# A change to a kernel

A Trainium2 kernel in raw Bass. Each change is traced through the code before it is run; then its result is given, and at the end why.

## The inputs

From the reference program:

~~~python
kernel_name = 'mk_conv_seq_d2_conv_nchw512_r2_df1198'
~~~

The reference program's inputs, by name, type and shape:

~~~text
x: float32 [4, 256, 32, 32]
L0_conv_wq: float32 [256, 256]
L0_conv_wk: float32 [256, 256]
L0_conv_wv: float32 [256, 256]
L0_conv_dw_kernel: float32 [768, 1, 5, 5]
L0_conv_pw_kernel: float32 [768, 8, 1, 1]
L0_conv_proj_kernel: float32 [256, 512, 1, 1]
L0_conv_bn_gamma: float32 [256]
L0_conv_bn_beta: float32 [256]
L0_conv_bn_mean: float32 [256]
L0_conv_bn_var: float32 [256]
L1_conv_f_w: float32 [256, 256]
L1_conv_f_b: float32 [256]
L1_conv_g_w: float32 [256, 256]
L1_conv_g_b: float32 [256]
L1_conv_h_w: float32 [256, 256]
L1_conv_h_b: float32 [256]
L1_conv_o_w: float32 [256, 256]
L1_conv_o_b: float32 [256]
~~~

## The kernel

This version passes the check below. Parts that the changes do not touch are left out, as marked.

~~~python
from contextlib import ExitStack
import numpy as np
import concourse.bass as bass
from concourse import mybir
ALU = mybir.AluOpType
ACT = mybir.ActivationFunctionType
AX = mybir.AxisListType
F32 = mybir.dt.float32
F32R = mybir.dt.float32r
P = 128
B = 4
C = 256
SIDE = 32
N = SIDE * SIDE
CK = C // P
HALF = N // 2
NB = N // P
D = 8
HEADS = C // D
HPT = P // D
TILES = 3 * CK
TAPS = 5
PAD = TAPS // 2
ROW = SIDE + PAD
IMG = (SIDE + 2 * PAD) * ROW + PAD
IMG += -IMG % 4
KV0 = PAD * ROW
RB = -(-SIDE * ROW // P)
SCW = P + 1
SDW = P + HPT
ATT_EPS = 1e-15
BN_EPS = 1e-5
NORM_EPS = 1e-5
NTAPS = TAPS * TAPS
CONV_STEPS = TILES * NTAPS
A_BANKS = 4
D_BANKS = 2
A_RAW, A_KVT, A_PWQ, A_PWKV, A_TR, A_HT = 2 * TILES, RB, 2 * CK, NB, 2 * CK, NB // 2
D_SC, D_OUT, D_PROJ, D_FG = 1, NB, 2 * CK, 4 * CK
A_FIRST = A_RAW + A_KVT + A_TR
A_BODY = A_FIRST + A_PWQ + A_PWKV + A_TR + A_HT
D_FIRST = D_SC + D_OUT
D_BODY = 2 * D_FIRST + D_PROJ + D_FG
def conv_seq_kernel(nc, x, wqkv, dw, pw, proj, bn, fgw, hw, ow, l1b, masks, out):
    with ExitStack() as ctx:
        def sb(name, shape, dt=F32):
            return ctx.enter_context(nc.sbuf_tensor(name, shape, dt))
        def sem(name):
            return ctx.enter_context(nc.semaphore(name))
        x_in = sb("x_in", [P, CK, N])
        hi = sb("hi", [P, CK, N], F32R)
        lo = sb("lo", [P, CK, N], F32R)
        raw = sb("raw", [P, TILES, IMG])
        conv = sb("conv", [P, TILES, N])
        qp = sb("qp", [P, 4, N])
        kv = sb("kv", [P, RB * C + NB * C])
        vt = sb("vt", [P, RB, CK, SCW + 1])
        sd = sb("sd", [P, CK, SDW])
# ... lines 59 to 70 left out
        dw_sb = sb("dw_sb", [P, TILES, NTAPS])
# ... lines 72 to 76 left out
        ident = mask_sb[:, 0:P]
# ... lines 78 to 80 left out
        ot = kv[:, RB * C:].rearrange("p (j c) -> p j c", c=C)
        pt = kv[:, 0:NB * HALF].rearrange("p (j q) -> p j q", q=HALF)
        ht = oc[:, 2:4, :].rearrange("p a (j c) -> p (a j) c", c=C)
        nf = qp[:, 0:CK, :]
        raw_img = raw[:, :, 0:(SIDE + 2 * PAD) * ROW].rearrange("p t (y x) -> p t y x", x=ROW)
        wqkv_st = conv[:, 0:2, :].rearrange("p a n -> p (a n)")[:, 0:CK * TILES * P].rearrange(
            "p (k m) -> p k m", k=CK)
# ... lines 88 to 93 left out
        neg_max, row_sum, row_rcp = (small[:, i, :] for i in (5, 6, 7))
# ... lines 95 to 99 left out
        ps = ctx.enter_context(nc.psum_tensor("ps", [P, 8, 512], F32))
        acc = ps[:, 6:8, :].rearrange("p a n -> p (a n)").rearrange("p (y x) -> p y x", x=SIDE)
# ... lines 102 to 106 left out
        prep_dve = sem("prep_dve")
# ... lines 108 to 111 left out
        a_full = sem("a_full")
        a_free = sem("a_free")
        d_full = sem("d_full")
        d_free = sem("d_free")
        conv_dve = sem("conv_dve")
        dve_step = sem("dve_step")
        res_biased = sem("res_biased")
        var_ready = sem("var_ready")
        rstd_ready = sem("rstd_ready")
# ... lines 121 to 128 left out
        p_ready = sem("p_ready")
        t_full = sem("t_full")
# ... lines 131 to 133 left out
        STEPS_OUT = 2 * NB
        STEPS_BODY = 2 * STEPS_OUT + 2
        PREP_STEPS = 4
        def a_base(b):
            return A_FIRST + A_BODY * b
        def d_base(b):
            return D_FIRST + D_BODY * b
        def a_offsets(with_next):
            o, at = {}, 0
            for name, n in (("pwq", A_PWQ), ("pwkv", A_PWKV), ("raw", A_RAW * with_next), ("kvt", A_KVT * with_next),
                            ("tr_pw", A_TR), ("tr_raw", A_TR * with_next), ("ht", A_HT)):
                o[name] = at
                at += n
            return o
        def d_offsets(with_next):
            o, at = {}, 0
            for name, n in (("sc_pw", D_SC), ("out_pw", D_OUT), ("sc_raw", D_SC * with_next),
                            ("out_raw", D_OUT * with_next), ("proj", D_PROJ), ("fg", D_FG)):
                o[name] = at
                at += n
            return o
        FIRST_A = {"raw": 0, "kvt": A_RAW, "tr_raw": A_RAW + A_KVT}
        FIRST_D = {"sc_raw": 0, "out_raw": D_SC}
        def a_bank(slot):
            return ps[:, slot % A_BANKS, :]
        def d_bank(slot):
            return ps[:, 4 + slot % D_BANKS, :]
        print('left', nc.sbuf_bytes_remaining)
        block = ctx.enter_context(nc.Block())
        @block.sync
        def _(sp):
            def load_x(b):
                sp.dma_start(x_in[:], x[b]).then_inc(x_loaded, 16)
            def load_residual(b):
                sp.dma_start(x1[:], x[b]).then_inc(res_loaded, 16)
            def body(b, with_next):
                if with_next:
                    sp.wait_ge(lo_ready, 2 * (b + 1))
                    load_x(b + 1)
                for q in range(2):
                    cols = slice(q * HALF, (q + 1) * HALF)
                    sp.wait_ge(pv_free, 4 * b + 2 * (q + 1))
                    sp.dma_start(out[b][:, :, cols], x1[:, :, cols]).then_inc(stored, 16)
                sp.wait_ge(stored, 32 * (b + 1))
                if with_next:
                    load_residual(b + 1)
            sp.dma_start(wqkv_st, wqkv).then_inc(w_loaded, 16)
            load_x(0)
            sp.dma_start(mask_sb[:], masks).then_inc(w_loaded, 16)
            sp.dma_start(dw_sb[:], dw).then_inc(w_loaded, 16)
            sp.dma_start(bn_sb[:], bn).then_inc(w_loaded, 16)
            sp.dma_start(l1b_sb[:], l1b).then_inc(w_loaded, 16)
            sp.dma_start(fg_st, fgw).then_inc(w_loaded, 16)
            sp.dma_start(hw_st, hw).then_inc(w_loaded, 16)
            sp.dma_start(ow_st, ow).then_inc(w_loaded, 16)
            sp.dma_start(pw_sb[:], pw).then_inc(w_loaded, 16)
            sp.dma_start(proj_sb[:], proj).then_inc(w_loaded, 16)
            load_residual(0)
            with sp.Fori(0, B - 1) as b:
                body(b, True)
            body(B - 1, False)
        @block.tensor
        def _(pe):
            def wait_slot(free, count, banks):
                if not isinstance(count, int) or count >= banks:
                    pe.wait_ge(free, count - banks + 1)
            def split_product(dst, terms):
                n = 3 * len(terms)
                k = 0
                for lh, ll, rh, rl in terms:
                    for l, r in ((lh, rh), (lh, rl), (ll, rh)):
                        mm = pe.matmul(dst, l, r, start=(k == 0), stop=(k == n - 1))
                        k += 1
                return mm
            def raw_qkv(b, base, slot):
                for u in range(A_RAW):
                    t, h = u // 2, u % 2
                    if u < 2:
                        pe.wait_ge(lo_ready, 2 * b + h + 1)
                    wait_slot(a_free, base + u, A_BANKS)
                    cols = slice(h * HALF, (h + 1) * HALF)
                    split_product(a_bank(slot + u), [
                        (wqkv_hi[:, k, t * P:(t + 1) * P], wqkv_lo[:, k, t * P:(t + 1) * P],
                         hi[:, k, cols], lo[:, k, cols]) for k in range(CK)]).then_inc(a_full, 1)
            def kv_transposes(b, base, slot, raw_done):
                pe.wait_ge(a_free, raw_done)
                for j in range(A_KVT):
                    wait_slot(a_free, base + j, A_BANKS)
                    n = min(P, IMG - KV0 - j * P)
                    for t in range(CK, TILES):
                        c0 = (t - CK) * P
                        mm = pe.transpose(a_bank(slot + j)[0:n, c0:c0 + P],
                                          raw[:, t, KV0 + j * P:KV0 + j * P + n], ident)
                    mm.then_inc(a_full, 1)
            def scores(base, slot, kv_done, blocks):
                pe.wait_ge(a_free, kv_done)
                wait_slot(d_free, base, D_BANKS)
                dst = d_bank(slot)
                for h in range(CK):
                    for j in range(blocks):
                        mm = pe.matmul(dst[:, h * C:h * C + SCW], kt[:, j, h * P:(h + 1) * P],
                                       vt[:, j, h, 0:SCW], start=(j == 0), stop=(j == blocks - 1))
                mm.then_inc(d_full, 1)
            def outputs(base, slot, q0):
                pe.wait_ge(d_free, base)
                for j in range(D_OUT):
                    wait_slot(d_free, base + j, D_BANKS)
                    dst = d_bank(slot + j)
                    for h in range(CK):
                        mm = pe.matmul(dst[:, h * SDW:(h + 1) * SDW], qp[:, q0 + h, j * P:(j + 1) * P],
                                       sd[:, h, :], start=True, stop=True)
                    mm.then_inc(d_full, 1)
            def out_transposes(base, slot, out_done):
                for u in range(A_TR):
                    t, h = u // 2, u % 2
                    pe.wait_ge(d_free, out_done)
                    wait_slot(a_free, base + u, A_BANKS)
                    for i in range(4):
                        mm = pe.transpose(a_bank(slot + u)[:, i * P:(i + 1) * P],
                                          ot[:, 4 * h + i, t * P:(t + 1) * P], ident)
                    mm.then_inc(a_full, 1)
# ... lines 255 to 267 left out
            def p_transposes(b, i):
                pe.wait_ge(p_ready, 8 * b + i + 1)
                for u in range(2):
                    if i > 0:
                        pe.wait_ge(t_free, 16 * b + 2 * (i - 1) + u + 1)
                    if i == NB // 2:
                        pe.wait_ge(pv_free, 4 * b + u + 1)
                    for j in range(4):
                        key = (4 * u + j) * P
                        mm = pe.transpose(ps[:, 4 + u, j * P:(j + 1) * P], qp[:, i % 4, key:key + P], ident)
                    mm.then_inc(t_full, 1)
            def values(b, q):
                pe.wait_ge(t_free, 16 * b + 8 * (q + 1))
                for c in range(CK):
                    for j in range(NB):
                        mm = pe.matmul(ps[:, 4 + c, :], ht[:, j, c * P:(c + 1) * P], pt[:, j, :],
                                       start=(j == 0), stop=(j == NB - 1))
                    mm.then_inc(pv_full, 1)
            def body(b, with_next):
                ao, do = a_offsets(with_next), d_offsets(with_next)
                a0, d0 = a_base(b), d_base(b)
                for u in range(A_PWQ):
                    t, h = u // 2, u % 2
                    pe.wait_ge(conv_dve, CONV_STEPS * b + NTAPS * (t + 1))
                    wait_slot(a_free, a0 + u, A_BANKS)
                    pe.matmul(a_bank(u), pw_sb[:, t, :], conv[:, t, h * HALF:(h + 1) * HALF],
                              start=True, stop=True).then_inc(a_full, 1)
                pe.wait_ge(conv_dve, CONV_STEPS * (b + 1))
                for j in range(A_PWKV):
                    u = ao["pwkv"] + j
                    wait_slot(a_free, a0 + u, A_BANKS)
                    for t in range(CK, TILES):
                        c0 = (t - CK) * P
                        mm = pe.matmul(a_bank(u)[:, c0:c0 + P], conv[:, t, j * P:(j + 1) * P], pw_sb[:, t, :],
                                       start=True, stop=True)
                    mm.then_inc(a_full, 1)
                if with_next:
                    raw_qkv(b + 1, a0 + ao["raw"], ao["raw"])
                scores(d0, 0, a0 + ao["pwkv"] + A_PWKV, NB)
                if with_next:
                    kv_transposes(b + 1, a0 + ao["kvt"], ao["kvt"], a0 + ao["kvt"])
                outputs(d0 + do["out_pw"], do["out_pw"], CK)
                if with_next:
                    scores(d0 + do["sc_raw"], do["sc_raw"], a0 + ao["kvt"] + A_KVT, RB)
                out_transposes(a0 + ao["tr_pw"], ao["tr_pw"], d0 + do["out_pw"] + D_OUT)
                if with_next:
                    outputs(d0 + do["out_raw"], do["out_raw"], 0)
                pe.wait_ge(a_free, a0 + ao["tr_pw"] + A_TR)
                for u in range(D_PROJ):
                    c, h = u // 2, u % 2
                    s = do["proj"] + u
                    wait_slot(d_free, d0 + s, D_BANKS)
                    for k in range(2 * CK):
                        mm = pe.matmul(d_bank(s), proj_sb[:, k, c * P:(c + 1) * P],
                                       oc[:, k, h * HALF:(h + 1) * HALF], start=(k == 0), stop=(k == 2 * CK - 1))
                    mm.then_inc(d_full, 1)
                if with_next:
                    out_transposes(a0 + ao["tr_raw"], ao["tr_raw"], d0 + do["out_raw"] + D_OUT)
# ... lines 326 to 357 left out
            for m in range(CK):
                for k in range(CK):
                    mm = pe.matmul(ps[:, 6, m * C:(m + 1) * C], hw_st[:, k, m * P:(m + 1) * P], ow_st[:, k, :],
                                   start=(k == 0), stop=(k == CK - 1))
            mm.then_inc(prep_pe, 1)
            for m in range(CK):
                for k in range(CK):
                    mm = pe.matmul(ps[:, 7, m:m + 1], ow_st[:, k, m * P:(m + 1) * P], h_b[:, k:k + 1],
                                   start=(k == 0), stop=(k == CK - 1))
            mm.then_inc(prep_pe, 1)
            pe.wait_ge(prep_dve, 2)
            raw_qkv(0, FIRST_A["raw"], 0)
            kv_transposes(0, FIRST_A["kvt"], FIRST_A["kvt"], A_RAW)
            scores(FIRST_D["sc_raw"], 0, A_RAW + A_KVT, RB)
            outputs(FIRST_D["out_raw"], FIRST_D["out_raw"], 0)
            out_transposes(FIRST_A["tr_raw"], FIRST_A["tr_raw"], D_FIRST)
            pe.wait_ge(a_free, A_FIRST)
            with pe.Fori(0, B - 1) as b:
                body(b, True)
            body(B - 1, False)
        @block.scalar
        def _(act):
            def split_x(b):
                act.wait_ge(x_loaded, 16 * (b + 1))
                for h in range(2):
                    cols = slice(h * HALF, (h + 1) * HALF)
                    act.activation(hi[:, :, cols], x_in[:, :, cols], ACT.Copy).then_inc(hi_ready, 1)
            def raw_qkv(base, slot):
                for u in range(A_RAW):
                    t, h = u // 2, u % 2
                    act.wait_ge(a_full, base + u + 1)
                    src = a_bank(slot + u)
                    if t < CK:
                        act.activation(qp[:, t, h * HALF:(h + 1) * HALF], src, ACT.Relu)
                    y0 = PAD + h * SIDE // 2
                    act.copy(raw_img[:, t, y0:y0 + SIDE // 2, PAD:PAD + SIDE],
                             src.rearrange("p (y x) -> p y x", x=SIDE)).then_inc(a_free, 1)
            def keys_values(base, slot, units, used):
                if used is not None:
                    act.wait_ge(d_full, used)
                for j in range(units):
                    act.wait_ge(a_full, base + j + 1)
                    src = a_bank(slot + j)
                    act.activation(kt[:, j, :], src[:, 0:C], ACT.Relu)
                    act.copy(vt[:, j, :, 0:P], src[:, C:2 * C].rearrange("p (h d) -> p h d", h=CK)).then_inc(a_free, 1)
            def out_transposes(base, slot, o0):
                for u in range(A_TR):
                    t, h = u // 2, u % 2
                    act.wait_ge(a_full, base + u + 1)
                    act.copy(oc[:, o0 + t, h * HALF:(h + 1) * HALF], a_bank(slot + u)).then_inc(a_free, 1)
            def body(b, with_next):
                ao, do = a_offsets(with_next), d_offsets(with_next)
                a0, d0 = a_base(b), d_base(b)
                if with_next:
                    split_x(b + 1)
                for u in range(A_PWQ):
                    t, h = u // 2, u % 2
                    act.wait_ge(a_full, a0 + u + 1)
                    act.activation(qp[:, CK + t, h * HALF:(h + 1) * HALF], a_bank(u), ACT.Relu).then_inc(a_free, 1)
                keys_values(a0 + ao["pwkv"], ao["pwkv"], A_PWKV, None)
                act.wait_ge(res_loaded, 16 * (b + 1))
                for k in range(CK):
                    mm = act.activation(x1[:, k, :], x1[:, k, :], ACT.Identity, bias=bn_shift[:, k:k + 1])
                mm.then_inc(res_biased, 1)
                if with_next:
                    raw_qkv(a0 + ao["raw"], ao["raw"])
                    keys_values(a0 + ao["kvt"], ao["kvt"], A_KVT, d0 + do["sc_pw"] + D_SC)
                out_transposes(a0 + ao["tr_pw"], ao["tr_pw"], CK)
                if with_next:
                    act.wait_ge(d_full, d0 + do["proj"] + D_PROJ)
                    out_transposes(a0 + ao["tr_raw"], ao["tr_raw"], 0)
                for u in range(A_HT):
                    s = ao["ht"] + u
                    act.wait_ge(a_full, a0 + s + 1)
                    act.copy(ht[:, 2 * u:2 * u + 2, :],
                             a_bank(s).rearrange("p (i c) -> p i c", i=2)).then_inc(a_free, 1)
                act.wait_ge(norm_ready, b + 1)
                act.activation(hi[:], nf, ACT.Copy).then_inc(norm_hi, 1)
                for u in range(D_FG):
                    w, c, h = u // 4, (u // 2) % 2, u % 2
                    act.wait_ge(d_full, d0 + do["fg"] + u + 1)
                    act.activation((f_hi, g_hi)[w][:, c, h * HALF:(h + 1) * HALF], d_bank(do["fg"] + u),
                                   ACT.Identity, bias=(f_b, g_b)[w][:, c:c + 1]).then_inc(fg_hi_ready, 1)
                def exps(i):
                    act.wait_ge(max_ready, 8 * b + i + 1)
                    if i >= 4:
                        act.wait_ge(t_full, 16 * b + 2 * (i - 4) + 2)
                    pair = 2 * (i % 2)
                    act.activation(qp[:, i % 4, :], ps[:, pair:pair + 2, :].rearrange("p a n -> p (a n)"), ACT.Exp,
                                   bias=neg_max[:, i:i + 1], accum_out=row_sum[:, i:i + 1]).then_inc(exp_done, 1)
                def normalise(i):
                    act.wait_ge(exp_done, 8 * b + i + 1)
                    act.wait_ge(rcp_ready, 8 * b + i + 1)
                    act.mul(qp[:, i % 4, :], qp[:, i % 4, :], row_rcp[:, i:i + 1]).then_inc(p_ready, 1)
                def transposed(i):
                    for u in range(2):
                        act.wait_ge(t_full, 16 * b + 2 * i + u + 1)
                        if i == NB // 2 and u == 0:
                            act.wait_ge(pv_full, 4 * b + 2)
                        q = (i % 4) * P
                        act.copy(pt[:, 4 * u:4 * u + 4, q:q + P],
                                 ps[:, 4 + u, :].rearrange("p (j q) -> p j q", j=4)).then_inc(t_free, 1)
                for i in range(NB + 2):
                    if i < NB:
                        exps(i)
                    if 1 <= i <= NB:
                        normalise(i - 1)
                    if i >= 2:
                        transposed(i - 2)
            act.wait_ge(w_loaded, 160)
            act.activation(wqkv_hi[:], wqkv_st, ACT.Copy).then_inc(prep_act, 1)
            act.activation(fg_hi[:], fg_st, ACT.Copy).then_inc(prep_act, 1)
            split_x(0)
            act.wait_ge(prep_pe, 1)
            act.copy(oh_w[:], ps[:, 6, :].rearrange("p (k m) -> p k m", k=CK)).then_inc(prep_act, 1)
            act.wait_ge(prep_pool, 1)
            raw_qkv(FIRST_A["raw"], 0)
            keys_values(FIRST_A["kvt"], FIRST_A["kvt"], A_KVT, None)
            out_transposes(FIRST_A["tr_raw"], FIRST_A["tr_raw"], 0)
            act.wait_ge(prep_dve, 3)
            with act.Fori(0, B - 1) as b:
                act.wait_ge(conv_dve, CONV_STEPS * (b + 1))
                body(b, True)
            body(B - 1, False)
        @block.vector
        def _(dve):
            def tap(out_ap, t, i, prev, eng):
                dy, dx = divmod(i, TAPS)
                src = raw_img_tap(t, dy, dx)
                w = dw_sb[:, t, i:i + 1]
                if i == 0:
                    return eng.tensor_scalar(out_ap, src, w, None, ALU.mult)
                return eng.scalar_tensor_tensor(out_ap, src, w, prev, ALU.mult, ALU.add)
            def conv_taps(b, r0, c0, first, last):
                for n in range(first, min(last, CONV_STEPS)):
                    t, i = n // NTAPS, n % NTAPS
                    if i == 0:
                        dve.wait_ge(a_free, r0 + 2 * (t + 1))
                    if n > 0:
                        dve.wait_ge(conv_dve, CONV_STEPS * b + n)
                    if i == NTAPS - 1 and c0 is not None:
                        dve.wait_ge(a_full, c0)
                    final = conv[:, t, :].rearrange("p (y x) -> p y x", x=SIDE)
                    tap(final if i == NTAPS - 1 else acc, t, i, acc, dve).then_inc(conv_dve, 1)
                return last
            def split_x(b):
                for h in range(2):
                    dve.wait_ge(hi_ready, 2 * b + h + 1)
                    cols = slice(h * HALF, (h + 1) * HALF)
                    dve.tensor_tensor(lo[:, :, cols], x_in[:, :, cols], hi[:, :, cols].bitcast(F32),
                                      ALU.subtract).then_inc(lo_ready, 1)
            def scores(base, slot):
                dve.wait_ge(d_full, base + 1)
                src = d_bank(slot)
                for h in range(CK):
                    num0, den0 = (HPT, 0) if h == 0 else (0, P)
                    dve.tensor_tensor(sd[:, h, num0:num0 + P], src[:, h * C:h * C + P], mask_blk, ALU.mult)
                    op = dve.tensor_scalar(sd[:, h, den0:den0 + HPT], mask_head, src[:, h * C + P:h * C + P + 1], None,
                                           ALU.mult)
                op.then_inc(d_free, 1)
            def outputs(base, slot, steps, ot_used, taps):
                for j in range(D_OUT):
                    dve.wait_ge(d_full, base + j + 1)
                    if j == 0 and ot_used is not None:
                        dve.wait_ge(a_full, ot_used)
                    src = d_bank(slot + j)
                    dn = den[:, j % 2, :]
                    dve.tensor_scalar(dn.rearrange("p (h g) -> p h g", h=CK),
                                      head_dens(src), ATT_EPS, None, ALU.add).then_inc(dve_step, 1)
                    taps(1)
                    dve.wait_ge(dve_step, steps + 2 * j + 1)
                    dve.reciprocal(dn, dn).then_inc(dve_step, 1)
                    taps(1)
                    dve.wait_ge(dve_step, steps + 2 * j + 2)
                    dve.tensor_tensor(ot[:, j, :].rearrange("p (g d) -> p g d", d=D),
                                      src[:, HPT:HPT + C].rearrange("p (g d) -> p g d", d=D),
                                      dn.unsqueeze(2).to_broadcast([P, CK * HPT, D]), ALU.mult).then_inc(d_free, 1)
            def body(b, with_next):
                ao, do = a_offsets(with_next), d_offsets(with_next)
                a0, d0 = a_base(b), d_base(b)
                s0 = PREP_STEPS + STEPS_OUT + STEPS_BODY * b
                done = [0]
                def taps(n):
                    if with_next:
                        conv_taps(b + 1, a0 + ao["raw"], a0 + ao["raw"], done[0], done[0] + n)
                        done[0] += n
                if with_next:
                    split_x(b + 1)
# ... lines 546 to 593 left out
                def final(q):
                    cols = slice(q * HALF, (q + 1) * HALF)
                    for c in range(CK):
                        dve.wait_ge(pv_full, 4 * b + 2 * q + c + 1)
                        dve.scalar_tensor_tensor(x1[:, c, cols], ps[:, 4 + c, :], oh_b[:, c:c + 1], x1[:, c, cols],
                                                 ALU.add, ALU.add).then_inc(pv_free, 1)
                for i in range(NB + 1):
# ... lines 601 to 605 left out
                    if i >= 1:
                        dve.wait_ge(exp_done, 8 * b + i)
                        dve.reciprocal(row_rcp[:, i - 1:i], row_sum[:, i - 1:i]).then_inc(rcp_ready, 1)
                        taps(4 if i != NB // 2 + 2 else 6)
                    if i == NB // 2 + 2:
                        final(0)
                taps(CONV_STEPS)
                final(1)
            def raw_img_tap(t, dy, dx):
                o = dy * ROW + dx
                return raw[:, t, o:o + SIDE * ROW].rearrange("p (y x) -> p y x", x=ROW)[:, :, 0:SIDE]
            def head_dens(src):
                groups = src[:, 0:CK * SDW].rearrange("p (c g) -> p c g", g=HPT)
                return groups[:, 0:CK * SDW // HPT:CK * SDW // HPT - 1, :]
            dve.memset(vt[:, :, :, P:SCW + 1], 1.0)
            dve.memset(sd[:], 0.0)
            dve.memset(minus_half, -0.5).then_inc(prep_dve, 1)
            dve.wait_ge(w_loaded, 160)
            dve.wait_ge(prep_act, 2)
# ... lines 625 to 628 left out
            dve.wait_ge(prep_pool, 2)
            dve.tensor_tensor(bn_scale, bn_tmp, gamma, ALU.mult).then_inc(dve_step, 1)
            dve.wait_ge(dve_step, 2)
            dve.tensor_tensor(bn_tmp, bn_scale, mean, ALU.mult).then_inc(dve_step, 1)
            dve.wait_ge(dve_step, 3)
            dve.tensor_tensor(bn_shift, beta, bn_tmp, ALU.subtract).then_inc(prep_dve, 1)
            dve.wait_ge(prep_pe, 2)
            dve.tensor_tensor(oh_b, ps[:, 7, 0:CK], o_b, ALU.add).then_inc(dve_step, 1)
            dve.wait_ge(dve_step, 4)
            dve.wait_ge(prep_act, 3)
            conv_taps(0, 0, None, 0, 40)
            scores(FIRST_D["sc_raw"], 0)
            outputs(FIRST_D["out_raw"], FIRST_D["out_raw"], PREP_STEPS, None, lambda n: None)
            conv_taps(0, 0, None, 40, CONV_STEPS)
            with dve.Fori(0, B - 1) as b:
                body(b, True)
            body(B - 1, False)
        @block.gpsimd
        def _(pool):
            def rstd(b):
                pool.wait_ge(var_ready, b + 1)
                pool.tensor_tensor(stat_rstd, stat_ve, minus_half, ALU.pow).then_inc(rstd_ready, 1)
            pool.memset(raw[:], 0.0).then_inc(prep_pool, 1)
            pool.wait_ge(dve_step, 1)
            pool.tensor_tensor(bn_tmp, bn_ve, minus_half, ALU.pow).then_inc(prep_pool, 1)
            with pool.Fori(0, B - 1) as b:
                rstd(b)
            rstd(B - 1)
def _partitioned(a, rows):
    return np.ascontiguousarray(np.moveaxis(a.reshape(rows, P, *a.shape[1:]), 0, 1))
def kernel(x, L0_conv_wq, L0_conv_wk, L0_conv_wv, L0_conv_dw_kernel, L0_conv_pw_kernel, L0_conv_proj_kernel,
# ... lines 660 to 692 left out
    ins = [nc.dram_tensor(n, v.shape, mybir.dt.from_np(v.dtype), kind="ExternalInput").ap() for n, v in arrays.items()]
    out = nc.dram_tensor("out_dram", (B, P, CK, N), F32, kind="ExternalOutput").ap()
# ... lines 695 to 700 left out
~~~

## The check

Each version is built for the chip and then run in the instruction-level simulator with its race detector on. The run must end, and the outputs must be finite and agree with the reference within bounds. A version can fail by a data race, a semaphore race, a deadlock, NaN or inf, wrong values, a read of memory that it has not written, or a refusal by the build. The simulator fills memory that was never written with NaN and refuses most reads of bytes that still belong to an earlier tile.

## Change 1, to the kernel above

~~~diff
--- before.py
+++ after.py
@@ -32,12 +32,19 @@
 BN_EPS = 1e-5
 NORM_EPS = 1e-5
 NTAPS = TAPS * TAPS
-CONV_STEPS = TILES * NTAPS
+DVE_TILES = (2, 3, 0, 1)
+POOL_TILES = (4, 5)
+KV_TILES = (2, 4, 5, 3)
+Q_TILES = (0, 1)
+DVE_TAPS = len(DVE_TILES) * NTAPS
+PRODUCTS = len(POOL_TILES) * NTAPS
+POOL_ADDS = PRODUCTS - len(POOL_TILES)
+RSTD_AT = 26
 A_BANKS = 4
 D_BANKS = 2
-A_RAW, A_KVT, A_PWQ, A_PWKV, A_TR, A_HT = 2 * TILES, RB, 2 * CK, NB, 2 * CK, NB // 2
+A_RAWKV, A_RAWQ, A_KVT, A_PWQ, A_PWKV, A_TR, A_HT = 2 * len(KV_TILES), 2 * len(Q_TILES), RB, 2 * CK, NB, 2 * CK, NB // 2
 D_SC, D_OUT, D_PROJ, D_FG = 1, NB, 2 * CK, 4 * CK
-A_FIRST = A_RAW + A_KVT + A_TR
+A_FIRST = A_RAWKV + A_KVT + A_RAWQ + A_TR
 A_BODY = A_FIRST + A_PWQ + A_PWKV + A_TR + A_HT
 D_FIRST = D_SC + D_OUT
 D_BODY = 2 * D_FIRST + D_PROJ + D_FG
@@ -52,7 +59,8 @@
         lo = sb("lo", [P, CK, N], F32R)
         raw = sb("raw", [P, TILES, IMG])
         conv = sb("conv", [P, TILES, N])
-        qp = sb("qp", [P, 4, N])
+        qp = sb("qp", [P, CK, N])
+        prod = sb("prod", [P, 2, N])
         kv = sb("kv", [P, RB * C + NB * C])
         vt = sb("vt", [P, RB, CK, SCW + 1])
         sd = sb("sd", [P, CK, SDW])
@@ -81,7 +89,7 @@
         ot = kv[:, RB * C:].rearrange("p (j c) -> p j c", c=C)
         pt = kv[:, 0:NB * HALF].rearrange("p (j q) -> p j q", q=HALF)
         ht = oc[:, 2:4, :].rearrange("p a (j c) -> p (a j) c", c=C)
-        nf = qp[:, 0:CK, :]
+        nf = qp[:, :, :]
         raw_img = raw[:, :, 0:(SIDE + 2 * PAD) * ROW].rearrange("p t (y x) -> p t y x", x=ROW)
         wqkv_st = conv[:, 0:2, :].rearrange("p a n -> p (a n)")[:, 0:CK * TILES * P].rearrange(
             "p (k m) -> p k m", k=CK)
@@ -114,6 +122,8 @@
         d_full = sem("d_full")
         d_free = sem("d_free")
         conv_dve = sem("conv_dve")
+        prod_ready = sem("prod_ready")
+        conv_pool = sem("conv_pool")
         dve_step = sem("dve_step")
         res_biased = sem("res_biased")
         var_ready = sem("var_ready")
@@ -140,8 +150,8 @@
             return D_FIRST + D_BODY * b
         def a_offsets(with_next):
             o, at = {}, 0
-            for name, n in (("pwq", A_PWQ), ("pwkv", A_PWKV), ("raw", A_RAW * with_next), ("kvt", A_KVT * with_next),
-                            ("tr_pw", A_TR), ("tr_raw", A_TR * with_next), ("ht", A_HT)):
+            for name, n in (("pwq", A_PWQ), ("pwkv", A_PWKV), ("raw_kv", A_RAWKV * with_next),
+                            ("kvt", A_KVT * with_next), ("raw_q", A_RAWQ * with_next), ("tr_pw", A_TR), ("tr_raw", A_TR * with_next), ("ht", A_HT)):
                 o[name] = at
                 at += n
             return o
@@ -152,13 +162,16 @@
                 o[name] = at
                 at += n
             return o
-        FIRST_A = {"raw": 0, "kvt": A_RAW, "tr_raw": A_RAW + A_KVT}
+        FIRST_A = {"raw_kv": 0, "kvt": A_RAWKV, "raw_q": A_RAWKV + A_KVT, "tr_raw": A_RAWKV + A_KVT + A_RAWQ}
         FIRST_D = {"sc_raw": 0, "out_raw": D_SC}
         def a_bank(slot):
             return ps[:, slot % A_BANKS, :]
         def d_bank(slot):
             return ps[:, 4 + slot % D_BANKS, :]
         print('left', nc.sbuf_bytes_remaining)
+        def tap_view(t, i):
+            o = i // TAPS * ROW + i % TAPS
+            return raw[:, t, o:o + SIDE * ROW].rearrange("p (y x) -> p y x", x=ROW)[:, :, 0:SIDE]
         block = ctx.enter_context(nc.Block())
         @block.sync
         def _(sp):
@@ -205,9 +218,9 @@
                         mm = pe.matmul(dst, l, r, start=(k == 0), stop=(k == n - 1))
                         k += 1
                 return mm
-            def raw_qkv(b, base, slot):
-                for u in range(A_RAW):
-                    t, h = u // 2, u % 2
+            def raw_qkv(b, base, slot, tiles):
+                for u in range(2 * len(tiles)):
+                    t, h = tiles[u // 2], u % 2
                     if u < 2:
                         pe.wait_ge(lo_ready, 2 * b + h + 1)
                     wait_slot(a_free, base + u, A_BANKS)
@@ -234,13 +247,14 @@
                         mm = pe.matmul(dst[:, h * C:h * C + SCW], kt[:, j, h * P:(h + 1) * P],
                                        vt[:, j, h, 0:SCW], start=(j == 0), stop=(j == blocks - 1))
                 mm.then_inc(d_full, 1)
-            def outputs(base, slot, q0):
+            def outputs(base, slot, q_done):
                 pe.wait_ge(d_free, base)
+                pe.wait_ge(a_free, q_done)
                 for j in range(D_OUT):
                     wait_slot(d_free, base + j, D_BANKS)
                     dst = d_bank(slot + j)
                     for h in range(CK):
-                        mm = pe.matmul(dst[:, h * SDW:(h + 1) * SDW], qp[:, q0 + h, j * P:(j + 1) * P],
+                        mm = pe.matmul(dst[:, h * SDW:(h + 1) * SDW], qp[:, h, j * P:(j + 1) * P],
                                        sd[:, h, :], start=True, stop=True)
                     mm.then_inc(d_full, 1)
             def out_transposes(base, slot, out_done):
@@ -274,7 +288,7 @@
                         pe.wait_ge(pv_free, 4 * b + u + 1)
                     for j in range(4):
                         key = (4 * u + j) * P
-                        mm = pe.transpose(ps[:, 4 + u, j * P:(j + 1) * P], qp[:, i % 4, key:key + P], ident)
+                        mm = pe.transpose(ps[:, 4 + u, j * P:(j + 1) * P], qp[:, i % 2, key:key + P], ident)
                     mm.then_inc(t_full, 1)
             def values(b, q):
                 pe.wait_ge(t_free, 16 * b + 8 * (q + 1))
@@ -286,13 +300,13 @@
             def body(b, with_next):
                 ao, do = a_offsets(with_next), d_offsets(with_next)
                 a0, d0 = a_base(b), d_base(b)
+                pe.wait_ge(conv_dve, DVE_TAPS * (b + 1))
                 for u in range(A_PWQ):
                     t, h = u // 2, u % 2
-                    pe.wait_ge(conv_dve, CONV_STEPS * b + NTAPS * (t + 1))
                     wait_slot(a_free, a0 + u, A_BANKS)
                     pe.matmul(a_bank(u), pw_sb[:, t, :], conv[:, t, h * HALF:(h + 1) * HALF],
                               start=True, stop=True).then_inc(a_full, 1)
-                pe.wait_ge(conv_dve, CONV_STEPS * (b + 1))
+                pe.wait_ge(conv_pool, POOL_ADDS * (b + 1))
                 for j in range(A_PWKV):
                     u = ao["pwkv"] + j
                     wait_slot(a_free, a0 + u, A_BANKS)
@@ -302,16 +316,17 @@
                                        start=True, stop=True)
                     mm.then_inc(a_full, 1)
                 if with_next:
-                    raw_qkv(b + 1, a0 + ao["raw"], ao["raw"])
+                    raw_qkv(b + 1, a0 + ao["raw_kv"], ao["raw_kv"], KV_TILES)
                 scores(d0, 0, a0 + ao["pwkv"] + A_PWKV, NB)
                 if with_next:
                     kv_transposes(b + 1, a0 + ao["kvt"], ao["kvt"], a0 + ao["kvt"])
-                outputs(d0 + do["out_pw"], do["out_pw"], CK)
-                if with_next:
+                outputs(d0 + do["out_pw"], do["out_pw"], a0 + A_PWQ)
+                if with_next:
+                    raw_qkv(b + 1, a0 + ao["raw_q"], ao["raw_q"], Q_TILES)
                     scores(d0 + do["sc_raw"], do["sc_raw"], a0 + ao["kvt"] + A_KVT, RB)
                 out_transposes(a0 + ao["tr_pw"], ao["tr_pw"], d0 + do["out_pw"] + D_OUT)
                 if with_next:
-                    outputs(d0 + do["out_raw"], do["out_raw"], 0)
+                    outputs(d0 + do["out_raw"], do["out_raw"], a0 + ao["raw_q"] + A_RAWQ)
                 pe.wait_ge(a_free, a0 + ao["tr_pw"] + A_TR)
                 for u in range(D_PROJ):
                     c, h = u // 2, u % 2
@@ -366,10 +381,11 @@
                                    start=(k == 0), stop=(k == CK - 1))
             mm.then_inc(prep_pe, 1)
             pe.wait_ge(prep_dve, 2)
-            raw_qkv(0, FIRST_A["raw"], 0)
-            kv_transposes(0, FIRST_A["kvt"], FIRST_A["kvt"], A_RAW)
-            scores(FIRST_D["sc_raw"], 0, A_RAW + A_KVT, RB)
-            outputs(FIRST_D["out_raw"], FIRST_D["out_raw"], 0)
+            raw_qkv(0, 0, 0, KV_TILES)
+            kv_transposes(0, FIRST_A["kvt"], FIRST_A["kvt"], A_RAWKV)
+            raw_qkv(0, FIRST_A["raw_q"], FIRST_A["raw_q"], Q_TILES)
+            scores(FIRST_D["sc_raw"], 0, FIRST_A["kvt"] + A_KVT, RB)
+            outputs(FIRST_D["out_raw"], FIRST_D["out_raw"], FIRST_A["raw_q"] + A_RAWQ)
             out_transposes(FIRST_A["tr_raw"], FIRST_A["tr_raw"], D_FIRST)
             pe.wait_ge(a_free, A_FIRST)
             with pe.Fori(0, B - 1) as b:
@@ -382,9 +398,9 @@
                 for h in range(2):
                     cols = slice(h * HALF, (h + 1) * HALF)
                     act.activation(hi[:, :, cols], x_in[:, :, cols], ACT.Copy).then_inc(hi_ready, 1)
-            def raw_qkv(base, slot):
-                for u in range(A_RAW):
-                    t, h = u // 2, u % 2
+            def raw_qkv(base, slot, tiles, products):
+                for u in range(2 * len(tiles)):
+                    t, h = tiles[u // 2], u % 2
                     act.wait_ge(a_full, base + u + 1)
                     src = a_bank(slot + u)
                     if t < CK:
@@ -392,7 +408,21 @@
                     y0 = PAD + h * SIDE // 2
                     act.copy(raw_img[:, t, y0:y0 + SIDE // 2, PAD:PAD + SIDE],
                              src.rearrange("p (y x) -> p y x", x=SIDE)).then_inc(a_free, 1)
-            def keys_values(base, slot, units, used):
+                    products(u)
+            def conv_products(b, images, used, first, last):
+                for n in range(first, min(last, PRODUCTS)):
+                    t, i = POOL_TILES[n % 2], n // 2
+                    m = n - len(POOL_TILES)
+                    if n == 0:
+                        act.wait_ge(a_free, images)
+                        if used is not None:
+                            act.wait_ge(a_full, used)
+                    if m >= 2:
+                        act.wait_ge(conv_pool, POOL_ADDS * b + m - 1)
+                    dst = conv[:, t, :] if i == 0 else prod[:, m % 2, :]
+                    act.activation(dst.rearrange("p (y x) -> p y x", x=SIDE), tap_view(t, i), ACT.Copy,
+                                   scale=dw_sb[:, t, i:i + 1]).then_inc(prod_ready, 1)
+            def keys_values(base, slot, units, used, products):
                 if used is not None:
                     act.wait_ge(d_full, used)
                 for j in range(units):
@@ -400,37 +430,56 @@
                     src = a_bank(slot + j)
                     act.activation(kt[:, j, :], src[:, 0:C], ACT.Relu)
                     act.copy(vt[:, j, :, 0:P], src[:, C:2 * C].rearrange("p (h d) -> p h d", h=CK)).then_inc(a_free, 1)
-            def out_transposes(base, slot, o0):
+                    products(j)
+            def out_transposes(base, slot, o0, products):
                 for u in range(A_TR):
                     t, h = u // 2, u % 2
                     act.wait_ge(a_full, base + u + 1)
                     act.copy(oc[:, o0 + t, h * HALF:(h + 1) * HALF], a_bank(slot + u)).then_inc(a_free, 1)
+                    products(u)
+            def none(u):
+                pass
             def body(b, with_next):
                 ao, do = a_offsets(with_next), d_offsets(with_next)
                 a0, d0 = a_base(b), d_base(b)
+                done = [0]
+                def products(n):
+                    if with_next:
+                        conv_products(b + 1, a0 + ao["kvt"], a0 + ao["raw_kv"], done[0], done[0] + n)
+                        done[0] += n
+                def every(k):
+                    return lambda u: products(1) if u % k == k - 1 else None
                 if with_next:
                     split_x(b + 1)
                 for u in range(A_PWQ):
                     t, h = u // 2, u % 2
                     act.wait_ge(a_full, a0 + u + 1)
-                    act.activation(qp[:, CK + t, h * HALF:(h + 1) * HALF], a_bank(u), ACT.Relu).then_inc(a_free, 1)
-                keys_values(a0 + ao["pwkv"], ao["pwkv"], A_PWKV, None)
+                    act.activation(qp[:, t, h * HALF:(h + 1) * HALF], a_bank(u), ACT.Relu).then_inc(a_free, 1)
+                keys_values(a0 + ao["pwkv"], ao["pwkv"], A_PWKV, None, none)
                 act.wait_ge(res_loaded, 16 * (b + 1))
                 for k in range(CK):
                     mm = act.activation(x1[:, k, :], x1[:, k, :], ACT.Identity, bias=bn_shift[:, k:k + 1])
                 mm.then_inc(res_biased, 1)
                 if with_next:
-                    raw_qkv(a0 + ao["raw"], ao["raw"])
-                    keys_values(a0 + ao["kvt"], ao["kvt"], A_KVT, d0 + do["sc_pw"] + D_SC)
-                out_transposes(a0 + ao["tr_pw"], ao["tr_pw"], CK)
+                    act.wait_ge(conv_dve, DVE_TAPS * (b + 1))
+                    act.wait_ge(conv_pool, POOL_ADDS * (b + 1))
+                    raw_qkv(a0 + ao["raw_kv"], ao["raw_kv"], KV_TILES, none)
+                    products(2)
+                    keys_values(a0 + ao["kvt"], ao["kvt"], A_KVT, d0 + do["sc_pw"] + D_SC, every(2))
+                    products(3)
+                    raw_qkv(a0 + ao["raw_q"], ao["raw_q"], Q_TILES, every(1))
+                out_transposes(a0 + ao["tr_pw"], ao["tr_pw"], CK, every(2))
+                products(2)
                 if with_next:
                     act.wait_ge(d_full, d0 + do["proj"] + D_PROJ)
-                    out_transposes(a0 + ao["tr_raw"], ao["tr_raw"], 0)
+                    out_transposes(a0 + ao["tr_raw"], ao["tr_raw"], 0, every(1))
                 for u in range(A_HT):
                     s = ao["ht"] + u
                     act.wait_ge(a_full, a0 + s + 1)
                     act.copy(ht[:, 2 * u:2 * u + 2, :],
                              a_bank(s).rearrange("p (i c) -> p i c", i=2)).then_inc(a_free, 1)
+                    if u % 2:
+                        products(1)
                 act.wait_ge(norm_ready, b + 1)
                 act.activation(hi[:], nf, ACT.Copy).then_inc(norm_hi, 1)
                 for u in range(D_FG):
@@ -438,17 +487,19 @@
                     act.wait_ge(d_full, d0 + do["fg"] + u + 1)
                     act.activation((f_hi, g_hi)[w][:, c, h * HALF:(h + 1) * HALF], d_bank(do["fg"] + u),
                                    ACT.Identity, bias=(f_b, g_b)[w][:, c:c + 1]).then_inc(fg_hi_ready, 1)
+                    if u % 4 == 3:
+                        products(1)
                 def exps(i):
                     act.wait_ge(max_ready, 8 * b + i + 1)
-                    if i >= 4:
-                        act.wait_ge(t_full, 16 * b + 2 * (i - 4) + 2)
+                    if i >= 2:
+                        act.wait_ge(t_full, 16 * b + 2 * (i - 2) + 2)
                     pair = 2 * (i % 2)
-                    act.activation(qp[:, i % 4, :], ps[:, pair:pair + 2, :].rearrange("p a n -> p (a n)"), ACT.Exp,
+                    act.activation(qp[:, i % 2, :], ps[:, pair:pair + 2, :].rearrange("p a n -> p (a n)"), ACT.Exp,
                                    bias=neg_max[:, i:i + 1], accum_out=row_sum[:, i:i + 1]).then_inc(exp_done, 1)
                 def normalise(i):
                     act.wait_ge(exp_done, 8 * b + i + 1)
                     act.wait_ge(rcp_ready, 8 * b + i + 1)
-                    act.mul(qp[:, i % 4, :], qp[:, i % 4, :], row_rcp[:, i:i + 1]).then_inc(p_ready, 1)
+                    act.mul(qp[:, i % 2, :], qp[:, i % 2, :], row_rcp[:, i:i + 1]).then_inc(p_ready, 1)
                 def transposed(i):
                     for u in range(2):
                         act.wait_ge(t_full, 16 * b + 2 * i + u + 1)
@@ -460,10 +511,14 @@
                 for i in range(NB + 2):
                     if i < NB:
                         exps(i)
+                        products(1)
                     if 1 <= i <= NB:
                         normalise(i - 1)
+                        products(1)
                     if i >= 2:
                         transposed(i - 2)
+                        products(1)
+                products(PRODUCTS)
             act.wait_ge(w_loaded, 160)
             act.activation(wqkv_hi[:], wqkv_st, ACT.Copy).then_inc(prep_act, 1)
             act.activation(fg_hi[:], fg_st, ACT.Copy).then_inc(prep_act, 1)
@@ -471,34 +526,40 @@
             act.wait_ge(prep_pe, 1)
             act.copy(oh_w[:], ps[:, 6, :].rearrange("p (k m) -> p k m", k=CK)).then_inc(prep_act, 1)
             act.wait_ge(prep_pool, 1)
-            raw_qkv(FIRST_A["raw"], 0)
-            keys_values(FIRST_A["kvt"], FIRST_A["kvt"], A_KVT, None)
-            out_transposes(FIRST_A["tr_raw"], FIRST_A["tr_raw"], 0)
+            raw_qkv(0, 0, KV_TILES, none)
+            act.wait_ge(prep_dve, 2)
+            conv_products(0, A_RAWKV, None, 0, 2)
+            done = [2]
+            def products(u):
+                conv_products(0, None, None, done[0], done[0] + 1)
+                done[0] += 1
+            keys_values(FIRST_A["kvt"], FIRST_A["kvt"], A_KVT, None, products)
+            raw_qkv(FIRST_A["raw_q"], FIRST_A["raw_q"], Q_TILES, products)
+            out_transposes(FIRST_A["tr_raw"], FIRST_A["tr_raw"], 0, products)
+            conv_products(0, None, None, done[0], PRODUCTS)
             act.wait_ge(prep_dve, 3)
             with act.Fori(0, B - 1) as b:
-                act.wait_ge(conv_dve, CONV_STEPS * (b + 1))
                 body(b, True)
             body(B - 1, False)
         @block.vector
         def _(dve):
-            def tap(out_ap, t, i, prev, eng):
-                dy, dx = divmod(i, TAPS)
-                src = raw_img_tap(t, dy, dx)
+            def tap(dst, t, i):
                 w = dw_sb[:, t, i:i + 1]
                 if i == 0:
-                    return eng.tensor_scalar(out_ap, src, w, None, ALU.mult)
-                return eng.scalar_tensor_tensor(out_ap, src, w, prev, ALU.mult, ALU.add)
-            def conv_taps(b, r0, c0, first, last):
-                for n in range(first, min(last, CONV_STEPS)):
-                    t, i = n // NTAPS, n % NTAPS
+                    return dve.tensor_scalar(dst, tap_view(t, i), w, None, ALU.mult)
+                return dve.scalar_tensor_tensor(dst, tap_view(t, i), w, acc, ALU.mult, ALU.add)
+            def conv_taps(b, kv0, q0, c0, first, last):
+                for n in range(first, min(last, DVE_TAPS)):
+                    t, i = DVE_TILES[n // NTAPS], n % NTAPS
                     if i == 0:
-                        dve.wait_ge(a_free, r0 + 2 * (t + 1))
+                        made = q0 + 2 * (Q_TILES.index(t) + 1) if t in Q_TILES else kv0 + 2 * (KV_TILES.index(t) + 1)
+                        dve.wait_ge(a_free, made)
                     if n > 0:
-                        dve.wait_ge(conv_dve, CONV_STEPS * b + n)
+                        dve.wait_ge(conv_dve, DVE_TAPS * b + n)
                     if i == NTAPS - 1 and c0 is not None:
                         dve.wait_ge(a_full, c0)
                     final = conv[:, t, :].rearrange("p (y x) -> p y x", x=SIDE)
-                    tap(final if i == NTAPS - 1 else acc, t, i, acc, dve).then_inc(conv_dve, 1)
+                    tap(final if i == NTAPS - 1 else acc, t, i).then_inc(conv_dve, 1)
                 return last
             def split_x(b):
                 for h in range(2):
@@ -539,7 +600,7 @@
                 done = [0]
                 def taps(n):
                     if with_next:
-                        conv_taps(b + 1, a0 + ao["raw"], a0 + ao["raw"], done[0], done[0] + n)
+                        conv_taps(b + 1, a0 + ao["raw_kv"], a0 + ao["raw_q"], a0 + ao["raw_kv"], done[0], done[0] + n)
                         done[0] += n
                 if with_next:
                     split_x(b + 1)
@@ -609,11 +670,8 @@
                         taps(4 if i != NB // 2 + 2 else 6)
                     if i == NB // 2 + 2:
                         final(0)
-                taps(CONV_STEPS)
+                taps(DVE_TAPS)
                 final(1)
-            def raw_img_tap(t, dy, dx):
-                o = dy * ROW + dx
-                return raw[:, t, o:o + SIDE * ROW].rearrange("p (y x) -> p y x", x=ROW)[:, :, 0:SIDE]
             def head_dens(src):
                 groups = src[:, 0:CK * SDW].rearrange("p (c g) -> p c g", g=HPT)
                 return groups[:, 0:CK * SDW // HPT:CK * SDW // HPT - 1, :]
@@ -636,10 +694,10 @@
             dve.tensor_tensor(oh_b, ps[:, 7, 0:CK], o_b, ALU.add).then_inc(dve_step, 1)
             dve.wait_ge(dve_step, 4)
             dve.wait_ge(prep_act, 3)
-            conv_taps(0, 0, None, 0, 40)
+            conv_taps(0, 0, FIRST_A["raw_q"], None, 0, 12)
             scores(FIRST_D["sc_raw"], 0)
             outputs(FIRST_D["out_raw"], FIRST_D["out_raw"], PREP_STEPS, None, lambda n: None)
-            conv_taps(0, 0, None, 40, CONV_STEPS)
+            conv_taps(0, 0, FIRST_A["raw_q"], None, 12, DVE_TAPS)
             with dve.Fori(0, B - 1) as b:
                 body(b, True)
             body(B - 1, False)
@@ -648,11 +706,21 @@
             def rstd(b):
                 pool.wait_ge(var_ready, b + 1)
                 pool.tensor_tensor(stat_rstd, stat_ve, minus_half, ALU.pow).then_inc(rstd_ready, 1)
+            def conv_adds(b, first, last):
+                for m in range(first, last):
+                    t = POOL_TILES[m % 2]
+                    pool.wait_ge(prod_ready, PRODUCTS * b + m + len(POOL_TILES) + 1)
+                    if m >= 2:
+                        pool.wait_ge(conv_pool, POOL_ADDS * b + m - 1)
+                    pool.tensor_tensor(conv[:, t, :], conv[:, t, :], prod[:, m % 2, :], ALU.add).then_inc(conv_pool, 1)
             pool.memset(raw[:], 0.0).then_inc(prep_pool, 1)
             pool.wait_ge(dve_step, 1)
             pool.tensor_tensor(bn_tmp, bn_ve, minus_half, ALU.pow).then_inc(prep_pool, 1)
+            conv_adds(0, 0, POOL_ADDS)
             with pool.Fori(0, B - 1) as b:
+                conv_adds(b + 1, 0, RSTD_AT)
                 rstd(b)
+                conv_adds(b + 1, RSTD_AT, POOL_ADDS)
             rstd(B - 1)
 def _partitioned(a, rows):
     return np.ascontiguousarray(np.moveaxis(a.reshape(rows, P, *a.shape[1:]), 0, 1))
~~~

### Trace

1. The diff in order.
- Constants: `CONV_STEPS` = 150 is replaced by `DVE_TAPS` = 100, `PRODUCTS` = 50, `POOL_ADDS` = 48 and `RSTD_AT` = 26. `A_RAW` splits into 8 and 4.
- Buffers: `qp` shrinks to two planes, `prod` takes two, and `nf` covers all of `qp`. New semaphores are `prod_ready` and `conv_pool`.
- Slots: `raw_kv`, `kvt`, `raw_q` order in `a_offsets` and `FIRST_A`. `tap_view` replaces `raw_img_tap`.
- TensorE: `raw_qkv` takes tiles, `outputs` waits `q_done`, `p_transposes` uses `i % 2`, and the body waits on `conv_dve` and `conv_pool`.
- ScalarE: `conv_products` is added, with calls spread through the body; `exps` and `normalise` use two planes.
- VectorE: taps cover tiles 2, 3, 0, 1.
- GpSimd: `conv_adds` runs around `rstd(b)`.

2. Space and slot counts. `qp` drops 2 × 4096 B and `prod` adds 2 × 4096 B, so the sum is unchanged. `IMG` = 36·34+2 = 1226, rounded to 1228, and `RB` = ceil(1088/128) = 9. `A_FIRST` = 8+9+4+4 = 25, as 12+9+4 was. `A_BODY` = 25+4+8+4+4 = 45. With next, offsets are pwq 0, pwkv 4, raw_kv 12, kvt 20, raw_q 29, tr_pw 33, tr_raw 37, ht 41. The issue orders on TensorE and ScalarE both follow this list, which keeps `a_full` and `a_free` aligned.

3. Do pointwise q and raw q collide in the same `qp` planes? ScalarE writes raw q after `act.wait_ge(a_full, base + u + 1)`. Those matmuls are issued after `outputs(... a0 + A_PWQ)`, and the Trainium skill's tensor engine page says MATMULs start and complete in program order. The pointwise reads are therefore over. `outputs` for raw waits `a0 + 29 + 4`, which covers both q tiles. No collision.

4. Does the two-plane softmax hold? `exps(i)` waits `t_full` 16b+2(i-2)+2, so both transposes of row block i-2 have read plane i%2. At i = 2 that is 2; at i = 7 it is 12. The tight trip is i = 6: it needs `p_transposes(4)`, which needs `pv_free`, which `final(0)` gives at VectorE's i = 6. That needs `values(0)`, fed by `transposed(3)` in ScalarE's trip 5, and `exp_done` 8b+6 from `exps(5)`. Both precede `exps(6)`. The TensorE loop order here is left out, so only these printed links are cleared.

5. Do the products overwrite live bytes? Product n has m = n-2 and writes `prod[m % 2]` after `conv_pool` reaches 48b+m-1, meaning adds 0 to m-2 are done. The previous user of that plane was add m-2. Add m waits `prod_ready` 50b+m+3, which is product m+2, and its own tile's previous add by `conv_pool` 48b+m-1. The first two products write `conv[:, 4]` and `conv[:, 5]`, after `used` = a0+12 says the pointwise kv matmuls have read them. Operands are all SBUF, which GpSimd may touch. This chain is sound.

6. Are `raw` images protected? ScalarE's new waits `conv_dve` 100(b+1) and `conv_pool` 48(b+1) precede `raw_qkv(... KV_TILES ...)`. The products' reads are covered since the adds need them. The VectorE reads of tiles 0 and 1 are covered by the 100. Tile 3 waits kv0+8, tile 0 waits q0+2, tile 1 waits q0+4; each is the count after that tile's second half.

7. Does the prologue drain? GpSimd runs `conv_adds(0, 0, 48)` with no `rstd` between. ScalarE emits 2 products, then 9, 4 and 4, then the rest up to 50. Each wait on `conv_pool` is met by adds whose products already exist: product n needs add m-2 = n-4, which needs product n-2. All 50 come out and 48 adds follow.

8. Does the first Fori trip drain? GpSimd must execute `conv_adds(b + 1, 0, RSTD_AT)` before `rstd(b)`. For b = 0, add m = 25 waits `prod_ready` 50·1+25+2+1 = 78, which means 28 products of image 1. How many does ScalarE issue before `act.wait_ge(norm_ready, b + 1)`?

9. The count by hand, with `with_next` true:
- `products(2)` after raw kv: 2.
- `keys_values` with `every(2)` over 9 units, at u = 1, 3, 5, 7: 4, total 6.
- `products(3)`: 9.
- raw q with `every(1)`, 4 units: 13.
- `tr_pw` with `every(2)`, at u = 1, 3: 15.
- `products(2)`: 17.
- `tr_raw` with `every(1)`, 4 units: 21.
- `A_HT` = 4 with `if u % 2`, at u = 1, 3: 23.
The earlier calls with `none` (pointwise kv and raw kv) add nothing. The total is 23.

10. With 23 products `prod_ready` stands at 73. Adds may run up to m with m+3 ≤ 23, so m = 20, making 21 adds. Add 21 waits for 74. GpSimd's queue is held there, and `rstd(0)` behind it never starts, so `rstd_ready` stays 0. ScalarE's next product lies in the f/g loop, after `norm_ready`.

11. Does `norm_ready` need `rstd_ready`? The VectorE lines that compute the normalised `nf` are left out. The printed names give the link: GpSimd takes `stat_ve` after `var_ready` and writes `stat_rstd` for the normalisation, `nf` is what `act.activation(hi[:], nf, ...)` reads, and no printed ScalarE or TensorE line consumes `rstd_ready`. The statistic's only evident user is the step producing `nf`. The ring is then closed: ScalarE waits on VectorE, VectorE on GpSimd, GpSimd on ScalarE. It does not depend on timing, since the counts are fixed by the program.

12. Could ScalarE's own waits stall it sooner? Product 22 has m = 20 and needs 19 adds beyond the base, while 21 can be had. VectorE's taps on tile 0 begin at n = 50. Calls that give taps are left out, so this is not decided, though any stall there would be of the same kind.

13. Weighing. The buffer handovers of steps 3 to 6 each close on a line. The shortage of 23 products against the 28 demanded by `RSTD_AT` = 26 is met on every schedule in the first loop trip, and no racing access precedes it in the printed lines. The forecast is a hang in which GpSimd waits for `prod_ready` 74 while ScalarE waits for `norm_ready`. The remaining doubt is the unprinted VectorE wait on `rstd_ready`.

Verdict before the run: it deadlocks (chance of passing: 4 in 100).

### Result

The version deadlocked.

~~~text
DeadlockException: Deadlock detected!
simulate(): machine quiescent with 8 timeline(s) still parked — deadlock:
  Core 0: PL waits for ACT, ACT waits for DVE, DVE waits for PL.
  The program has branches, so an instruction said to be still to come may never run.
  Core 0: PL is stuck at I-4055 (RegisterAlu, just before kernel.py:715): prod_ready (Sem115) is 73 and must be >= 74. ACT I-1938 (Activation, kernel.py:423) adds 1 on each pass of its loop, and ACT is stuck in that loop at I-2140; 49 more instructions would add to it.
  Core 0: ACT is stuck at I-2140 (Activation, kernel.py:484): norm_ready (Sem121) is 0 and must be >= 1. DVE I-3205 (TensorScalarPtr, kernel.py:641) would add 1, but comes 1 instruction after I-3204, where DVE is stuck; 1 more instruction would add to it.
  Core 0: DVE is stuck at I-3204 (TensorScalarPtr, kernel.py:641): rstd_ready (Sem120) is 0 and must be >= 1. PL I-4087 (TensorTensor, kernel.py:708) would add 1, but comes 14 instructions after I-4055, where PL is stuck; 1 more instruction would add to it.
  Core 0: SP is stuck at I-4265 (FusedRegOps, just before kernel.py:189): pv_free (Sem133) is 0 and must be >= 2. DVE I-3389 (TensorScalarPtr, kernel.py:659) would add 1, but comes 91 instructions after I-3204, where DVE is stuck; 7 more instructions would add to it.
  Core 0: PE is stuck at I-842 (RegisterAlu, just before kernel.py:218): norm_lo (Sem123) is 0 and must be >= 1. DVE I-3212 (TensorTens
~~~

## Trying a fix

Steps 8 to 11 found it. GpSimd holds at `prod_ready` 73 short of 74, which is add 21 of image 1, so ScalarE's `norm_ready` and VectorE's `rstd_ready` stay 0. With 23 products issued only 21 adds can precede `rstd(b)`; `RSTD_AT` must not exceed that. The message's end is cut.

~~~diff
--- before.py
+++ after.py
@@ -40,5 +40,5 @@
 PRODUCTS = len(POOL_TILES) * NTAPS
 POOL_ADDS = PRODUCTS - len(POOL_TILES)
-RSTD_AT = 26
+RSTD_AT = 21
 A_BANKS = 4
 D_BANKS = 2
~~~

The last add before `rstd(b)` is now m = 20, which waits for 50(b+1)+23, exactly what ScalarE supplies before `norm_ready`. Later products 23 and 24 need 20 and 21 adds, already made; product 25 needs add 21, which follows `rstd(b)`. Total adds, buffers and arithmetic order stay the same. The remaining risk is the softmax part that the hang hid: its two planes depend on left-out TensorE order, likely sound, and its values are still unchecked. Chance of passing: 87 in 100.

The patched version passed the check.

The run confirms that 23 products suffice for 21 early adds and that the softmax phase, which the hang had hidden, completes with values in bounds; the patched version was not run on a chip. The patch cures the fault and gives up five adds that the change placed ahead of `rstd(b)`. No product is spare at that point. Five more products on ScalarE before `norm_ready` would be another place to mend, untested.

## Why change 1 failed

The rule comes from the code and the message: work placed ahead of `rstd(b)` in GpSimd's program may need only products issued before ScalarE's wait on `norm_ready`. Before the change GpSimd's loop held `rstd(b)` alone, so no product stood in front of it.

The counts are fixed by the program, and the Trainium skill's page on debugging hangs names unsatisfiable semaphore waits as a cause, so a chip would hang too (not run).

The trace in hindsight. The forecast was right, and steps 8 to 10 decided it. One figure in step 12 is off by one: before product 22 is issued only 20 adds can be had, since add 20 waits for product 22 itself; 20 still exceeds the 19 needed, so its conclusion stands. Step 11 rested on left-out VectorE lines and inferred from names that `norm_ready` needs `rstd_ready`; the message settles that, with VectorE stuck one instruction before the increment of `norm_ready`. Step 12's doubt about an earlier stall in the taps is also settled: all 23 products were issued. Step 4 left the TensorE loop order open; the failing run never reached that phase, and the patched version, whose softmax lines are the same, gets through it.

To carry over. When a producer's work is interleaved by count with its other duties and the consumer has an urgent operation at a fixed position, count what the producer issues before the wait that depends on that operation, and compare it with what the consumer needs to reach it.
